# A change to a kernel

A Trainium2 kernel in raw Bass. Each change is traced through the code before it is run; then its result is given, and at the end why.

## The inputs

From the reference program:

~~~python
kernel_name = 'mk_prb_d2_jaxref_r8_11c064'
~~~

The reference program's inputs, by name, type and shape:

~~~text
L0_attn_h: float32 [4, 256, 256]
L0_attn_Wq_c: float32 [256, 64]
L0_attn_Wq_up: float32 [64, 2048]
L0_attn_Wk: float32 [256, 128]
L0_attn_Wv: float32 [256, 128]
L0_attn_W_comp: float32 [4096, 128]
L0_attn_q_norm_w: float32 [128]
L0_attn_k_norm_w: float32 [128]
L0_attn_sink: float32 [16]
L0_attn_Wg: float32 [4, 512, 256]
L0_attn_Wo: float32 [1024, 256]
L0_ffn_sw1: float32 [2, 256, 176]
L0_ffn_sb1: float32 [2, 176]
L0_ffn_sw2: float32 [2, 176, 256]
L0_ffn_sb2: float32 [2, 256]
L0_ffn_rw1: float32 [32, 256, 176]
L0_ffn_rb1: float32 [32, 176]
L0_ffn_rw2: float32 [32, 176, 256]
L0_ffn_rb2: float32 [32, 256]
L0_ffn_router_w: float32 [256, 32]
L0_ffn_router_b: float32 [32]
L1_attn_Wq: float32 [256, 256]
L1_attn_bq: float32 [256]
L1_attn_Wk: float32 [128, 256]
L1_attn_bk: float32 [128]
L1_attn_Wv: float32 [128, 256]
L1_attn_bv: float32 [128]
L1_attn_Wo: float32 [256, 256]
L1_attn_bo: float32 [256]
L1_attn_rand_matrix: float32 [8, 16]
L1_ffn_gate_kernel: float32 [256, 8]
L1_ffn_wi_0: float32 [8, 256, 256]
L1_ffn_wi_1: float32 [8, 256, 256]
L1_ffn_wo: float32 [8, 256, 256]
~~~

## The kernel

This version passes the check below. Parts that the changes do not touch are left out, as marked.

~~~python
from contextlib import ExitStack
import numpy as np
import concourse.bass as bass
from concourse import mybir
F32 = mybir.dt.float32
BF16 = mybir.dt.bfloat16
F16 = mybir.dt.float16
I32 = mybir.dt.int32
U32 = mybir.dt.uint32
ALU = mybir.AluOpType
ACT = mybir.ActivationFunctionType
AX = mybir.AxisListType.X
P = 128
B, S, HID = 4, 256, 256
T = B * S
NT = T // P
KC = HID // P
# ... lines 18 to 24 left out
NSR = P // NSUB
# ... lines 26 to 29 left out
E0, K0, DH, NSH = 32, 6, 176, 2
DHB = DH // 2
W1N, W2N = KC * DH, 2 * HID + 2
SHW = NSH * DH
NSP = -(-SHW // P)
SHL = SHW - (NSP - 1) * P
NW, NXT, NHT = 5, 3, 3
DHR = 96
ROW = HID + 2 * K0
NT0 = T * K0 // P + E0 - 1
H1, D1, HKV, E1, K1, MI = 16, 16, 8, 8, 2, 256
R1 = 8
EW1 = KC * 2 * MI + KC * HID
NT1 = T * K1 // P + E1 - 1
NHK = H1 + HKV
NQK = NHK * D1 // P
HF1 = NHK * R1
HR1 = P // D1 * R1
VRN = HKV * D1 + E1
# ... lines 49 to 61 left out
MAGIC = 1.5 * 2.0 ** 23
def constants():
# ... lines 64 to 79 left out
    c["ident"] = np.eye(P)
    c["before"] = p[:, None] < p[None]
    c["iota"] = np.tile(np.arange(P)[None], (P, 1))
    c["tokens"] = np.arange(NT + 1)[None] * P + p[:, None] + 1
    c["slots"] = np.arange(NT0)[None] * P + p[:, None]
    return {"table_" + k: np.ascontiguousarray(v, dtype=f) for k, v in c.items()}
class Steps:
    def __init__(self, eng, sem, base=0):
        self.eng, self.sem, self.base, self.n = eng, sem, base, 0
    def __call__(self, ins):
        ins.then_inc(self.sem, 1)
        self.n += 1
    def wait(self):
        self.eng.wait_ge(self.sem, self.base + self.n)
    def link(self, ins):
        self(ins)
        self.wait()
def bc(ap, shape):
    return ap.to_broadcast(shape)
def build(nc, a, out):
    ctx = ExitStack()
    sb = lambda name, cols, dt=F32, rows=P: ctx.enter_context(nc.sbuf_tensor(name, [rows, cols], dt))
    sem = lambda name: ctx.enter_context(nc.semaphore(name))
    v3 = lambda ap, n: ap.rearrange("p (a b) -> p a b", a=n)
    with ctx:
# ... lines 105 to 115 left out
        SW2 = sb("shared_w2", NSH * 2 * HID)
        B1S = sb("shared_b1_T", NSP)
        TA = sb("tiles", 3072)
        VA = sb("values", NT * D)
        CKP = sb("block_keys", D, rows=NB * B)
        QCT = sb("qc_T", NT * P)
        KWIN = sb("keys", B * NWIN * NKEY)
        IDN = sb("ident", P)
        WINDOW = sb("window", 3 * NWK)
        BLOCKS = sb("blocks_valid", NWIN * NB)
# ... lines 126 to 132 stand in the diff
        ZERO = sb("zeros", ROW)
        MHALF = sb("minus_half", H)
        RB = sb("router_bias", E0)
        RTW = sb("router_w", KC * E0)
        TOP = sb("top8", NT * 8)
        TOPI = sb("top8_index", NT * 8, U32)
        TOPF = sb("top8_float", NT * 8)
        GATE = sb("gates", NT * K0)
        GSUM = sb("gate_sums", 2 * NT)
        MASKB = sb("chosen_bf16", (NT + 1) * E0, BF16)
        CUMB = sb("chosen_before_bf16", (NT + 1) * E0, BF16)
        START = sb("starts", 4 * E0)
# ... lines 145 to 155 left out
        ps = [ctx.enter_context(nc.psum_tensor(f"bank{i}", [P, 512], F32)) for i in range(8)]
        xn, xnT = XN[:, 0:NT * HID], XN[:, NT * HID:]
        x3, xn3 = v3(X[:, :], NT), v3(xn, NT)
        xnT3 = v3(xnT, KC)
# ... lines 160 to 175 left out
        assert o1 - KC * 2 * D >= (E1 - 1) * EW1
        base = E1 * EW1
# ... lines 178 to 186 left out
        YG = cut1(TPB * K0 * HID)
# ... lines 188 to 193 left out
        WOS = cut1(H // 2 * HID)
        KRAW, KTMP = VWS[:, 0:NT * D], VWS[:, NT * D:2 * NT * D]
        BEFORE = TA[:, 0:P]
        def route_room(layer):
            room, n = (PBS, NT * K0 * E0) if layer == 0 else (WC, NT * K1 * E1)
            return room[:, 0:n], room[:, n:2 * n], room[:, 2 * n:2 * n + NT * E0], room[:, 2 * n + NT * E0:2 * n + 2 * NT * E0]
        def slots_float(layer):
            return route_room(layer)[2][:, 0:NT * K0]
        gs3 = v3(GS[:, :], NT)
        GY, SLOTID = MASKB[:, 0:2 * NT0].bitcast(F32), CUMB[:, 0:2 * NT0].bitcast(F32)
# ... lines 204 to 230 stand in the diff
            ONEH, PROD, LOGIT, CUM = route_room(layer)
            SLOTF = slots_float(layer)
            g3 = v3(GATE[:, 0:NT * K], NT)
            gates = gs3[:, :, 0:K0] if layer == 0 else g3
            pr = PROD[:, 0:NT * K * E].rearrange("p (t k e) -> p t k e", t=NT, k=K)
            oh = ONEH[:, 0:NT * K * E].rearrange("p (t k e) -> p t k e", t=NT, k=K)
            dve.wait_ge(gates_exp, layer + 1)
            st.link(nc.vector.reduce_sum(GSUM[:, 0:NT], g3, AX))
            st.link(nc.vector.reciprocal(GSUM[:, NT:], GSUM[:, 0:NT]))
            st(nc.vector.tensor_tensor(gates, g3, bc(GSUM[:, NT:].unsqueeze(2), [P, NT, K]), ALU.mult))
            dve.wait_ge(rank_ok, layer + 1)
            n = START[:, 0:E]
            st.link(nc.vector.tensor_scalar(n, bank[:, NT * E:(NT + 1) * E], 1.0 / P,
                                            (P - 1.0) / P - 0.5 + 0.5 / P, ALU.mult, ALU.add))
            st.link(nc.vector.tensor_scalar(n, n, MAGIC, -MAGIC, ALU.add, ALU.add))
            if layer == 0:
                st.link(nc.vector.tensor_scalar(n, n, 1.0, None, ALU.max))
            st.link(nc.vector.memset(START[:, E0:E0 + E], 1.0))
            st.link(nc.vector.tensor_tensor_scan(START[:, 2 * E0:2 * E0 + E], START[:, E0:E0 + E], n, 0.0,
                                                 ALU.mult, ALU.add))
            st.link(nc.vector.tensor_tensor(n, START[:, 2 * E0:2 * E0 + E], n, ALU.subtract))
            st.link(nc.vector.tensor_scalar(START[:, E0:E0 + E], n, float(P), None, ALU.mult))
            st.link(nc.vector.tensor_tensor(v3(CUM[:, 0:NT * E], NT), v3(bank[:, 0:NT * E], NT),
                                            bc(START[:, E0:E0 + E].unsqueeze(1), [P, NT, E]), ALU.add))
            for t in range(NT):
                st(nc.vector.tensor_tensor(pr[:, t], oh[:, t],
                                           bc(CUM[:, t * E:(t + 1) * E].unsqueeze(1), [P, K, E]), ALU.mult))
            st.wait()
            if layer == 0:
                nc.vector.tensor_reduce(gs3[:, :, K0:], pr, AX, ALU.add).then_inc(slots_ok, 1)
                dve.wait_ge(slots_ok, 1)
# ... lines 262 to 268 stand in the diff
        mt = [mroom[:, K0 * (P + NT0) + i * K0 * NT0:K0 * (P + NT0) + (i + 1) * K0 * NT0] for i in range(2)]
        MAPPS, EXPPS = 320, 400
        def map_dve_start(dve, st):
            slots = gs3[:, :, K0:]
# ... lines 273 to 294 stand in the diff
            for k in range(K0):
                ins = nc.tensor.matmul(ps[3][:, MAPPS:MAPPS + NT0], ma[t % 2][:, k * P:(k + 1) * P], mb[t % 2][:, k * NT0:(k + 1) * NT0],
                                       start=(t + k == 0), stop=(t == NT - 1 and k == K0 - 1))
            ins.then_inc(map_ps, 1)
        def map_dve_end(dve):
            dve.wait_ge(map_ps, NT)
            m = ps[3][:, MAPPS:MAPPS + NT0]
            nc.vector.tensor_scalar(GY, m, 0.0, TOK[:, NT:NT + 1], ALU.is_equal, ALU.mult).then_inc(pad_ok, 1)
            dve.wait_ge(pad_ok, 1)
            nc.vector.scalar_tensor_tensor(out=MAP[:, :], in0=m, scalar=-1.0, in1=GY, op0=ALU.add, op1=ALU.add).then_inc(map_ok, 1)
            nc.vector.tensor_scalar(TEX[0:1, :], ps[3][0:1, EXPPS:EXPPS + NT0], -1.0, None, ALU.add).then_inc(slots_ok, 1)
        def rank_pe(pe, E, bank, layer):
            pe.wait_ge(chosen, layer + 1)
            nc.tensor.matmul(bank[:, 0:(NT + 1) * E], BEFOREB[:, :], MASKB[:, 0:(NT + 1) * E], start=True, stop=False)
            for t in range(NT):
                later = bank[:, (t + 1) * E:(NT + 1) * E].rearrange("p (n e) -> p n e", e=E)
                ins = nc.tensor.matmul(later, ONESB[:, :], bc(MASKB[:, t * E:(t + 1) * E].unsqueeze(1), [P, NT - t, E]),
                                       start=False, stop=(t == NT - 1))
            ins.then_inc(rank_ok, 1)
        def layernorm_stats(dve, st, tiles):
            mv = v3(MV[:, :], NT)
            for t in tiles:
                st(nc.vector.bn_stats(STAT[:, 6 * t:6 * t + 6], x3[:, t, :]))
            st.wait()
            for t in tiles:
                ins = nc.vector.bn_aggr(mv[:, t, :], STAT[:, 6 * t:6 * t + 6])
                if t < tiles[-1]:
                    st(ins)
            ins.then_inc(ln_stats, 1)
        def layernorm_dve(dve, st, n, tiles):
# ... lines 325 to 327 left out
            for t in tiles:
                nc.vector.tensor_scalar(xn3[:, t, :], x3[:, t, :], mv[:, t, 0:1], RSTD[:, t:t + 1],
                                        ALU.subtract, ALU.mult).then_inc(xn_ok, 1)
        def layernorm_pool(pool, n, tiles):
            r = RSTD[:, tiles[0]:tiles[-1] + 1]
            pool.wait_ge(ln_stats, n)
            nc.gpsimd.tensor_scalar(r.unsqueeze(2), v3(MV[:, :], NT)[:, tiles[0]:tiles[-1] + 1, 1:2], LN_EPS, None,
                                    ALU.add).then_inc(ln_var, 1)
            pool.wait_ge(ln_var, n)
            nc.gpsimd.tensor_tensor(r, r, MHALF[:, 0:len(tiles)], ALU.pow).then_inc(ln_rstd, 1)
# ... lines 338 to 345 left out
        rw13 = v3(RW[:, 0:base], E1)
# ... lines 347 to 352 left out
        ld_e1, ld_w1, ld_s1 = (sem(n) for n in ("ld_experts1", "ld_attn1", "ld_small1"))
        init1 = sem("sums1_laid")
        x1t_ps, x1t_sb = sem("b_xT_psum"), sem("b_xT_sbuf")
        dve2 = sem("dve2")
        es_ok = sem("sink_exp")
        vw_ld = [sem(f"a_values_loaded{i}") for i in range(2)]
        (q_ps, q_ev, qsq, qss, qpow, q_mul, q_rot, qn, t_ps, t_sb, s_ps, th, s_rd, e_sb, pn, csub, cexp, cn,
         pt_ps, pt_sb, pv_ps, ao_sb, opg, op_sb, summed) = (
            sem("a_" + n) for n in (
# ... lines 362 to 364 left out
        added = [sem(f"sums_added{i}") for i in range(2)]
        sum_ld = [sem(f"sums_loaded{i}") for i in range(2)]
# ... lines 367 to 377 left out
        def load_values(sp, b, i):
# ... lines 379 to 382 left out
            lo = max(i - 2, 0) * NSR
            n = min(NWK, P - lo) if lo < P else 0
            if n:
                sp.dma_start(vw[0:n, i, :], VA[lo:lo + n, b * TPB * D:(b * TPB + 1) * D]).then_inc(vw_ld[b % 2], 16)
            if n < NWK:
                lo2 = max(lo - P, 0)
                sp.dma_start(vw[n:NWK, i, :], VA[lo2:lo2 + NWK - n, (b * TPB + 1) * D:(b * TPB + 2) * D]).then_inc(vw_ld[b % 2], 16)
        def up_queries(pe, t, j):
# ... lines 391 to 395 left out
            for lo in range(0, 512, HID):
                for i in range(2):
                    rows = slice(i * QC, (i + 1) * QC)
                    ins = nc.tensor.matmul(ps[QBANK[i]][:, lo:lo + HID], QCT[rows, t * P:(t + 1) * P], WQ[rows, j * 512 + lo:j * 512 + lo + HID],
                                           start=True, stop=True)
            ins.then_inc(q_ps, 1)
        def turn_queries(pe, t, k):
# ... lines 403 to 415 left out
            for h in range(4):
                ins = nc.tensor.transpose(ps[QBANK[(k + 1) % 2]][:, h * P:(h + 1) * P], q3[:, 4 * QORDER[k] + h, :], IDN[:, :])
# ... lines 418 to 433 left out
        def turn_probs(pe, t, s):
# ... lines 435 to 438 left out
            for hg in range(NG):
                ins = nc.tensor.transpose(ps[turned_bank(t, s)][0:NKEY, hg * P:(hg + 1) * P], PB[:, t % 2, s * NG + hg, :], IDN[:, :])
# ... lines 441 to 519 left out
        def take_queries(act, t, j, i):
# ... lines 521 to 526 left out
            nc.scalar.activation(SQ[:, k * 512:(k + 1) * 512], ps[QBANK[i]][:, :], ACT.Square)
            nc.scalar.activation(QB[t % 2][:, k * 512:(k + 1) * 512], ps[QBANK[i]][:, :], ACT.Copy).then_inc(q_ev, 1)
        def take_queries_T(act, t, k):
            act.wait_ge(t_ps, t * NG + k + 1)
            nc.scalar.activation(qt4[:, :, 4 * QORDER[k]:4 * QORDER[k] + 4, :].transpose([0, 2, 1, 3]),
                                 ps[QBANK[(k + 1) % 2]][:, :].rearrange("p (h s r) -> p h s r", h=4, s=NSUB), ACT.Copy).then_inc(t_sb, 1)
        def probs(act, t, s):
# ... lines 534 to 537 left out
            nc.scalar.activation(pb, v3(ps[2][:, 0:NG * NKEY], NG)[:, :, 0:NWK], ACT.Tanh, scale=SCALE / CAP).then_inc(th, 1)
            act.wait_ge(th, u + 1)
            nc.scalar.activation(pb, pb, ACT.Exp, scale=CAP).then_inc(e_sb, 1)
# ... lines 541 to 545 left out
        def probs_T(act, t, s):
# ... lines 547 to 549 left out
            nc.scalar.activation(PTB[s % 2][0:NKEY, :], ps[turned_bank(t, s)][0:NKEY, :], ACT.Copy).then_inc(pt_sb, 1)
        def outs(act, t, s):
# ... lines 552 to 554 left out
            nc.scalar.activation(ao4[:, :, s, :], v3(ps[out_bank(t, s)][:, :], H), ACT.Copy).then_inc(ao_sb, 1)
        def take_folded(act, i):
            act.wait_ge(wf_ps, i + 1)
            nc.scalar.activation(WC[:, 2 * i * HID:2 * (i + 1) * HID], ps[FOLDB[i % 2]][:, :], ACT.Copy).then_inc(wf_sb, 1)
# ... lines 559 to 593 left out
        def opening_norm(dve, st, hf):
            mv = v3(MV[:, :], NT)
            tiles = range(hf * NT // 2, (hf + 1) * NT // 2)
            for t in tiles:
# ... lines 598 to 601 left out
            for t in tiles:
                st(nc.vector.bn_aggr(mv[:, t, :], STAT[:, 6 * t:6 * t + 6]))
            st.wait()
            r = RSTD[:, tiles[0]:tiles[-1] + 1]
            st.link(nc.vector.tensor_scalar(r.unsqueeze(2), mv[:, tiles[0]:tiles[-1] + 1, 1:2], LN_EPS, None, ALU.add))
            st.link(inverse_root(st, r, len(tiles)))
            for t in tiles:
                nc.vector.tensor_scalar(xn3[:, t, :], x3[:, t, :], mv[:, t, 0:1], RSTD[:, t:t + 1],
                                        ALU.subtract, ALU.mult).then_inc(xn_ok, 1)
# ... lines 611 to 621 left out
        def query_rotate(dve, t, j):
# ... lines 623 to 636 left out
            nc.vector.tensor_tensor(x1, x1, tmp[1], ALU.subtract).then_inc(q_rot, 1)
# ... lines 638 to 667 left out
        def blocks_sub(dve, st, t):
# ... lines 669 to 672 left out
            st(nc.vector.tensor_tensor(CM[:, 32:48], SINK[:, 16:32], CM[:, 16:32], ALU.subtract))
            st.wait()
            nc.vector.tensor_tensor(cb, cb, bc(CM[:, 16:32].unsqueeze(2), [P, 16, NB]), ALU.subtract).then_inc(csub, 1)
# ... lines 676 to 722 left out
        ld_x, warm = [sem(f"ld_x{b}") for b in range(B)], sem("warm")
        ld_c, ld_rt, ld_sh, ld_aw, ld_cp, ld_wg, ld_ct = (
            sem(n) for n in ("ld_const", "ld_router", "ld_shared", "ld_attn_w", "ld_comp", "ld_wg", "ld_attn_tables"))
        x_st = sem("normed_stored")
        const_set = sem("const_set")
        dve1 = sem("dve1")
        xt_ps, xt_sb = sem("xT_psum"), sem("xT_sbuf")
        lg_ps = sem("logit_psum")
        sh_ps, sh_sb, so_ps, so_sb = (sem(n) for n in ("shared_h_psum", "shared_h_sbuf", "shared_o_psum", "shared_o_sbuf"))
        wf_ps, wf_sb = (sem(n) for n in ("fold_psum", "fold_sbuf"))
        kv_ps, kv_sb, qc_ps, qc_sb, ck_ps = (
            sem(n) for n in ("kv_psum", "kv_sbuf", "qc_psum", "qc_sbuf", "ck_psum"))
        kss, krr, kn_r, kt_ps, kt_sb = (sem(n) for n in ("k_squares", "k_rms", "k_normed", "kT_psum", "kT_sbuf"))
        css, crr, ck_r, kvp = (sem(n) for n in ("ck_squares", "ck_rms", "ck_ready", "pool_k"))
        sink_ok = sem("sinks_laid")
        wkv3, wqc3 = v3(WKV, KC), v3(WQC, KC)
        wcp3 = v3(WCP, M * KC)
        sw1 = v3(SW1[:, :], KC)
        sw2 = v3(SW2[:, 0:NSP * HID], NSP)
        va3 = v3(VA[:, :], NT)
        HF = T // 2
        sh3 = v3(QT[:, 0:NSP * HF], NSP)
        SHN = [P] * (NSP - 1) + [SHL]
        kraw3 = v3(KRAW, NT)
        N_WARM = 12
        N_C, N_AW = 16 * 4, 16 * 5
        gathered = [sem(f"tile_gathered{i}") for i in range(4)]
        gate_ok, gs_st = sem("gate_of_slot"), sem("gates_stored")
        zero_set, zero0 = sem("zero_set"), sem("zero0_done")
        ld, stq, (xT_ps, xT_sb, h_ps, h_sb, hT_ps, hT_sb, y_ps, y_sb, mid) = (
            [sem(f"tile_loaded{i}") for i in range(NW)], [sem(f"tile_stored{i}") for i in range(2)],
            [sem("tile_" + n) for n in ("xT_psum", "xT_sbuf", "h_psum", "h_sbuf", "hT_psum", "hT_sbuf", "y_psum", "y_sbuf", "silu")])
        def tile_experts(sp, g, n):
            return nc.values_load_multi_w_load_instructions(
                TEX[0:1, g:g + n], [mybir.EngineType.SP], min_val=0, max_val=E0 - 1,
                skip_runtime_bounds_check_because="a count of the experts that start at a tile or before, less one")[1]
# ... lines 759 to 778 left out
        def gate_dve(dve, g):
            if g < NT0:
                dve.wait_ge(gathered[g % 4], 16 * (g // 4 + 1))
                gates, slots = xt0[g % 4][:, HID:HID + K0], xt0[g % 4][:, HID + K0:]
                nc.vector.scalar_tensor_tensor(out=slots, in0=slots, scalar=SLOTID[:, g:g + 1], in1=gates,
                                               op0=ALU.is_equal, op1=ALU.mult, accum_out=GY[:, g:g + 1]).then_inc(gate_ok, 1)
        SHARED_UP, SHARED_DOWN = (4, 5, 4, 4, 0, 2), (0, 1, 0, 2)
        def expert_pe(pe, i):
            g = i
            if g < NT0:
                pe.wait_ge(gathered[g % 4], 16 * (g // 4 + 1))
                wait(pe, xT_sb, g)
                for k in range(KC):
                    ins = nc.tensor.transpose(ps[1][:, k * P:(k + 1) * P], xt0[g % 4][:, k * P:(k + 1) * P], IDN[:, :])
# ... lines 793 to 811 left out
        def expert_act(act, i):
            g = i
            if g < NT0:
# ... lines 815 to 817 left out
                nc.scalar.activation(xT0[g % NXT], ps[1][:, 0:HID], ACT.Copy).then_inc(xT_sb, 1)
            g = i - 2
            if 0 <= g < NT0:
# ... lines 821 to 824 left out
                nc.scalar.activation(hT[0:DHB, 0:P], ps[5][0:DHB, 0:P], ACT.Relu, bias=b1[:, 0:1])
                nc.scalar.activation(hT[0:DHB, P:2 * P], ps[5][0:DHB, P:2 * P], ACT.Relu, bias=b1[:, 1:2]).then_inc(hT_sb, 1)
            g = i - 4
            if g >= 0:
# ... lines 829 to 832 left out
                nc.scalar.activation(yt0[g % 4], ps[3][:, 0:HID], ACT.Copy, scale=GY[:, g:g + 1]).then_inc(y_sb, 1)
        def in_ring(tiles, length, r):
            return (tiles + length - 1 - r) // length * 16
        def turn_tokens(pe, t):
            pe.wait_ge(xn_ok, NT + t + 1)
            wait(pe, x1t_sb, t - 1)
            for k in range(KC):
                ins = nc.tensor.transpose(ps[t % 2][:, k * P:(k + 1) * P], xn3[:, t, k * P:(k + 1) * P], IDN[:, :])
            ins.then_inc(x1t_ps, 1)
        def take_tokens(act, t):
            act.wait_ge(x1t_ps, t + 1)
            nc.scalar.activation(xnT3[:, :, t * P:(t + 1) * P], v3(ps[t % 2][:, 0:HID], KC), ACT.Copy).then_inc(x1t_sb, 1)
# ... lines 845 to 860 left out
        NSL = NT * K1
# ... lines 862 to 867 left out
        NAK = HR1 + NHK
        ANG, ANGK = [WQ[:, NQK * HALF:], KWIN[:, 2 * NQK * HALF:]], [QT[:, NQK * HALF:], PTB[0]]
        QKB, ANGB, VRB, HB = (3, 5, 0), (4, 6, 0, 7), (2, 4, 6), (3, 5)
        VR_TILES = (range(0, 3), range(3, 6), range(6, NT))
        MAPC = 128
        x1_st, hst, hld = sem("normed1_stored"), sem("b_heads_stored"), [sem(f"b_heads_loaded{b}") for b in range(B)]
        part_ok = sem("first_sums_added")
        sum1_ld, f_ok, f_st = [[sem(f"sums1_loaded{i}_{b}") for b in range(B)] for i in range(2)], sem("f_combined"), sem("f_stored")
        (qk_ps, qk_sq, qk_rp, vr_ps, vr_ok, ang_ps, at_sb, an_ps, ssum, root, u_ok, apart, sines, squared, o_ok, oT_ps, oT_sb, ao_ps, ao_rd) = (
            sem("b_" + n) for n in (
                "qk_psum", "qk_squares", "qk_turned", "v_psum", "v_ready", "angles_psum", "angles_sbuf", "anglesT_psum", "square_sums", "roots", "turns",
                "differences", "sines", "sines_squared", "outs", "oT_psum", "oT_sbuf", "proj", "proj_read"))
        def queries_keys(pe, hf, c):
# ... lines 881 to 885 left out
            for k in range(KC):
                ins = nc.tensor.matmul(ps[QKB[c]][:, :], WQK[:, k, c * P:(c + 1) * P], xnT3[:, k, hf * HALF:(hf + 1) * HALF],
                                       start=(k == 0), stop=(k == KC - 1))
            ins.then_inc(qk_ps, 1)
        def square_qk(act, hf, c):
            act.wait_ge(qk_ps, hf * NQK + c + 1)
            nc.scalar.activation(QSQ[hf][:, c * HALF:(c + 1) * HALF], ps[QKB[c]][:, :], ACT.Square, bias=BQK[:, c:c + 1]).then_inc(qk_sq, 1)
# ... lines 893 to 898 left out
        def angles(pe, hf):
# ... lines 900 to 907 left out
            for c in range(NQK):
                if c < 2:
                    nc.tensor.matmul(ps[1][0:HR1, :], (rcos, rsin)[c], block((QCOS, QSIN)[c], 2), start=(c == 0), stop=(c == 1))
                lo = HR1 + (NQK - 1 - c) * P // D1
                ins = nc.tensor.matmul(ps[1][HR1:, :], BONES[:, lo:lo + HR1], block(QSQ, c), start=(c == 0), stop=(c == NQK - 1))
            ins.then_inc(ang_ps, 1)
        def take_angles(act, hf):
            for i, (bank, room, rows) in enumerate(((ps[7], ANG[hf], P), (ps[1], ANGK[hf], NAK))):
                act.wait_ge(ang_ps, 2 * hf + i + 1)
                nc.scalar.activation(room[0:rows, :], bank[0:rows, :], ACT.Copy).then_inc(at_sb, 1)
        def turn_angles(pe, i):
            pe.wait_ge(at_sb, 2 * (i // 2 + 1))
            for j in range(2):
                cols = slice((2 * i + j) % (NT // 2) * P, ((2 * i + j) % (NT // 2) + 1) * P)
                lo = j * (P + NAK)
                nc.tensor.transpose(ps[ANGB[i]][:, lo:lo + P], ANG[i // 2][:, cols], IDN[:, :])
                ins = nc.tensor.transpose(ps[ANGB[i]][:, lo + P:lo + P + NAK], ANGK[i // 2][0:NAK, cols], IDN[0:NAK, 0:NAK])
            ins.then_inc(an_ps, 1)
        def values_router(pe, t):
# ... lines 927 to 929 left out
            for k in range(KC):
                ins = nc.tensor.matmul(ps[VRB[t // 3]][:, t % 3 * VRN:(t % 3 + 1) * VRN], xnT3[:, k, t * P:(t + 1) * P], wvr3[:, k, :],
                                       start=(k == 0), stop=(k == KC - 1))
            ins.then_inc(vr_ps, 1)
        def take_values(dve, st, i):
            tiles = VR_TILES[i]
            n = len(tiles)
            dve.wait_ge(vr_ps, tiles[-1] + 1)
            got = v3(ps[VRB[i]][:, 0:n * VRN], n)
            st(nc.vector.tensor_copy(v3(route_room(1)[2][:, 0:NT * E1], NT)[:, tiles[0]:tiles[-1] + 1, :], got[:, :, HKV * D1:]))
            nc.vector.tensor_tensor(va3[:, tiles[0]:tiles[-1] + 1, :], got[:, :, 0:HKV * D1],
                                    bc(BV.unsqueeze(1), [P, n, HKV * D1]), ALU.add).then_inc(vr_ok, 1)
        def map1_dve(dve, st):
            slots = slots_float(1)[:, 0:NSL]
            st.link(nc.vector.tensor_scalar(MTILE1, slots, 1.0 / P, 0.5 / P - 0.5, ALU.mult, ALU.add))
            st.link(nc.vector.tensor_scalar(MTILE1, MTILE1, MAGIC, -MAGIC, ALU.add, ALU.add))
            st(nc.vector.scalar_tensor_tensor(out=MPOS1, in0=MTILE1, scalar=-float(P), in1=slots, op0=ALU.mult, op1=ALU.add))
            st.link(nc.vector.tensor_tensor(v3(MT1, NSL), bc(IOTA[:, 0:NT1].unsqueeze(1), [P, NSL, NT1]),
                                            bc(MTILE1.unsqueeze(2), [P, NSL, NT1]), ALU.is_equal))
            mtg = v3(MTG1, NSL)
            st(nc.vector.tensor_tensor(mtg[:, :, 0:NT1].rearrange("p (t k) n -> p t k n", t=NT), MT1.rearrange("p (t k n) -> p t k n", t=NT, k=K1),
                                       bc(TOK[:, 0:NT].unsqueeze(2).unsqueeze(3), [P, NT, K1, NT1]), ALU.mult))
            st(nc.vector.tensor_tensor(mtg[:, :, NT1:], v3(MT1, NSL), bc(GATE[:, 0:NSL].unsqueeze(2), [P, NSL, NT1]), ALU.mult))
            st.wait()
            nc.vector.tensor_tensor(v3(MA1, NSL), bc(IOTA[:, :].unsqueeze(1), [P, NSL, P]),
                                    bc(MPOS1.unsqueeze(2), [P, NSL, P]), ALU.is_equal).then_inc(map_a, 1)
        def map1_experts(dve, st):
            ge = AO[0:1, 1200:1200 + NT1 * E1].rearrange("p (i e) -> p i e", i=NT1)
            st.link(nc.vector.tensor_tensor(ge, bc(IOTA[0:1, 0:NT1].unsqueeze(2), [1, NT1, E1]),
                                            bc(START[0:1, 0:E1].unsqueeze(1), [1, NT1, E1]), ALU.is_ge))
            st.link(nc.vector.reduce_sum(AO[0:1, 1200 + NT1 * E1:1200 + NT1 * E1 + NT1], ge, AX))
            nc.vector.tensor_scalar(TEX1, AO[0:1, 1200 + NT1 * E1:1200 + NT1 * E1 + NT1], -1.0, None, ALU.add).then_inc(slots_ok, 1)
# ... lines 962 to 967 left out
        def map1_dve_end(dve, st):
# ... lines 969 to 971 left out
            st.link(nc.vector.tensor_scalar(GPAD, m, 0.0, TOK[:, NT:NT + 1], ALU.is_equal, ALU.mult))
# ... lines 973 to 985 left out
        def experts1(pe, i):
# ... lines 987 to 989 left out
            return dict(zip(g, nc.values_load_multi_w_load_instructions(
                TEX[0:1, g[0]:g[-1] + 1], [mybir.EngineType.PE], min_val=0, max_val=E1 - 1,
                skip_runtime_bounds_check_because="a count of the experts that start at a tile or before, less one")[1]))
        def expert1_pe(pe, i, e):
            g = i
            if g < NT1:
# ... lines 996 to 1000 left out
                for k in range(KC):
                    ins = nc.tensor.transpose(ps[2][:, k * P:(k + 1) * P], xt1[g % 4][:, k * P:(k + 1) * P], IDN[:, :])
# ... lines 1003 to 1015 left out
            if 0 <= g < NT1:
# ... lines 1017 to 1020 left out
                for k in range(KC):
                    ins = nc.tensor.transpose(ps[4][:, k * P:(k + 1) * P], hs1[g % 3][:, k * P:(k + 1) * P], IDN[:, :])
# ... lines 1023 to 1032 left out
        def expert1_act(act, i):
            g = i
            if g < NT1:
                act.wait_ge(xT_ps, NT0 + g + 1)
                wait(act, h_ps, g - 2)
                nc.scalar.activation(xT1[g % 3], ps[2][:, 0:HID], ACT.Copy).then_inc(xT_sb, 1)
# ... lines 1039 to 1045 left out
            if 0 <= g < NT1:
# ... lines 1047 to 1049 left out
                nc.scalar.activation(hT1[g % 2], ps[4][:, 0:MI], ACT.Copy).then_inc(hT_sb, 1)
            g = i - 5
            if g >= 0:
# ... lines 1053 to 1055 left out
                nc.scalar.activation(yt1[g % 4], ps[1][:, 0:HID], ACT.Copy, scale=GY1[:, g:g + 1]).then_inc(y_sb, 1)
# ... lines 1057 to 1082 left out
        def turns(dve, st, i):
# ... lines 1084 to 1087 left out
            st.link(nc.vector.tensor_scalar(WHOLE[i % 2], TURN[i % 2], MAGIC, -MAGIC, ALU.add, ALU.add))
            nc.vector.tensor_tensor(U[:, i * 2 * HF1:(i + 1) * 2 * HF1], TURN[i % 2], WHOLE[i % 2], ALU.subtract).then_inc(u_ok, 1)
        def differences(dve, t):
            u = v3(U, NT * NHK)[:, t * NHK:(t + 1) * NHK, :]
            dve.wait_ge(u_ok, t // 2 + 1)
            nc.vector.tensor_tensor(DIFF[t % 2].rearrange("p (h k e) -> p h k e", h=H1, k=HKV),
                                    bc(u[:, 0:H1].unsqueeze(2), [P, H1, HKV, R1]),
                                    bc(u[:, H1:].unsqueeze(1), [P, H1, HKV, R1]), ALU.subtract).then_inc(apart, 1)
        def sines_of(act, t):
            act.wait_ge(apart, t + 1)
            nc.scalar.activation(DIFF[t % 2], DIFF[t % 2], ACT.Sin, scale=3.1415925).then_inc(sines, 1)
        def squares_of(act, t):
            act.wait_ge(sines, t + 1)
            nc.scalar.activation(DIFF[t % 2], DIFF[t % 2], ACT.Square).then_inc(squared, 1)
# ... lines 1102 to 1113 left out
        def turn_heads(pe, b):
# ... lines 1115 to 1117 left out
            for j in range(TPB):
                for k in range(KC):
                    t = b * TPB + j
                    ins = nc.tensor.transpose(ps[HEADB[b % 2]][:, (j * KC + k) * P:(j * KC + k + 1) * P],
                                              VIN[:, t * HID + k * P:t * HID + (k + 1) * P], IDN[:, :])
            ins.then_inc(oT_ps, 1)
        def take_heads(act, b):
            act.wait_ge(oT_ps, b + 1)
            wait(act, ao_ps, b - 1)
            nc.scalar.activation(OT[b % 2], ps[HEADB[b % 2]][:, :], ACT.Copy).then_inc(oT_sb, 1)
# ... lines 1128 to 1140 left out
        def layer1_pe(pe):
# ... lines 1142 to 1152 left out
            rank_pe(pe, E1, ps[2], 1)
# ... lines 1154 to 1168 left out
            pe.wait_ge(ld_e1, 16 * 3 * KC * E1)
# ... lines 1170 to 1180 left out
        def layer1_act(act):
# ... lines 1182 to 1186 left out
            nc.scalar.activation(GATE[:, 0:NSL], GATE[:, 0:NSL], ACT.Exp).then_inc(gates_exp, 1)
# ... lines 1188 to 1209 left out
        def layer1_dve(dve, st):
# ... lines 1211 to 1219 left out
            dve.wait_ge(t_ps, NT * NG)
            layernorm_dve(dve, st, 1, TILES1[0])
            layernorm_dve(dve, st, 2, TILES1[1])
            take_out(dve, NT - 1)
            dve.wait_ge(op_sb, NT)
            layernorm_stats(dve, st, TILES1[2])
            for b in range(2):
                dve.wait_ge(vw_ld[b], 16 * N_VW * 2)
            take_values(dve, st, 0)
            layernorm_dve(dve, st, 3, TILES1[2])
# ... lines 1230 to 1235 stand in the diff
            route_dve_slots(dve, st, E1, K1, ps[2], 1)
            map1_dve(dve, st)
            map1_experts(dve, st)
            rope_qk(dve, 1, 0)
            rope_qk(dve, 1, 1)
            square_sums(dve, st, 0)
            rope_qk(dve, 1, 2)
            map1_dve_end(dve, st)
            norms(dve, st, 0)
            turns(dve, st, 0)
# ... lines 1246 to 1265 left out
            for i in range(2):
                r = (NT0 + NT1 + i) % 2
                for b in range(B):
                    dve.wait_ge(sum1_ld[r][b], 16)
                    if i:
                        dve.wait_ge(part_ok, b + 1)
                    x, y = (z[:, b * TPB * HID:(b + 1) * TPB * HID] for z in (X[:, :], SUMS1[r]))
                    nc.vector.tensor_tensor(x, x, y, ALU.add).then_inc(f_ok if i else part_ok, 1)
        with nc.Block() as block:
            @block.sync
# ... lines 1276 to 1282 stand in the diff
                sp.dma_start(SW1[:, :], a["shared_in"]).then_inc(ld_sh, 16)
                sp.dma_start(SW2[:, 0:NSP * HID], a["shared_out"]).then_inc(ld_sh, 16)
                sp.dma_start(B1S[:, :], a["shared_b1"]).then_inc(ld_sh, 16)
                sp.dma_start(WQC, a["w_qc"]).then_inc(ld_aw, 16)
                sp.dma_start(WKV, a["w_kv"]).then_inc(ld_aw, 16)
                sp.dma_start(KW[:, 0:2], a["norm_w"]).then_inc(ld_aw, 16)
                sp.dma_start(KWR, a["L0_attn_k_norm_w"].partition_broadcast(NB * B)).then_inc(ld_aw, 16)
                sp.dma_start(SINK[:, 0:H], a["L0_attn_sink"].partition_broadcast(P)).then_inc(ld_aw, 16)
                sp.dma_start(WCP, a["w_comp"]).then_inc(ld_cp, 16)
                for i in range(2):
# ... lines 1293 to 1375 left out
                for e1 in (0, 1, 2, 3, 4, E1 - 1):
                    for k in range(KC):
                        load_expert1(e1, k)
                for tiles in (range(NT - 1), range(NT - 1, NT)):
                    lo, hi = tiles[0], tiles[-1] + 1
                    sp.wait_ge(xn_ok, NT + hi)
                    sp.dma_start(xn1[lo * P:hi * P, :].rearrange("(t p) d -> p t d", p=P), xn3[:, lo:hi, :]).then_inc(x1_st, 16)
# ... lines 1383 to 1400 left out
                    sp.wait_ge(f_ok, b + 1)
                    sp.dma_start(rows[b], x3[:, b * TPB:(b + 1) * TPB, :]).then_inc(f_st, 16)
                sp.wait_ge(f_st, 16 * B)
            @block.gpsimd
            def _(pool):
                nc.gpsimd.memset(ZERO[:, :], 0.0).then_inc(zero_set, 1)
                pool.wait_ge(zero_set, 1)
                ready = Steps(pool, const_set)
                ready.link(nc.gpsimd.memset(MHALF[:, :], -0.5))
                ready.link(nc.gpsimd.memset(ONESB[:, :], 1.0))
# ... lines 1411 to 1416 stand in the diff
                gather_tile(pool, 0)
                gather_tile(pool, 1)
                pool.wait_ge(kss, 1)
                nc.gpsimd.tensor_scalar(RR[:, 0:NT], SSQ[:, 0:NT], 1.0 / D, RMS_EPS, ALU.mult, ALU.add).then_inc(kvp, 1)
                pool.wait_ge(kvp, 1)
                nc.gpsimd.tensor_tensor(RR[:, NT:2 * NT], RR[:, 0:NT], MHALF[:, 0:NT], ALU.pow).then_inc(krr, 1)
                gather_tile(pool, 2)
                gather_tile(pool, 3)
                pool.wait_ge(css, 1)
                nc.gpsimd.tensor_scalar(CM[0:NB * B, 1:2], CM[0:NB * B, 0:1], 1.0 / D, RMS_EPS, ALU.mult, ALU.add).then_inc(kvp, 1)
# ... lines 1427 to 1434 left out
                for n, tiles in enumerate(TILES1):
                    layernorm_pool(pool, n + 1, tiles)
# ... lines 1437 to 1448 left out
            def _(act):
                for t in range(NT):
                    act.wait_ge(xt_ps, t + 1)
                    nc.scalar.activation(xnT3[:, :, t * P:(t + 1) * P], v3(ps[t % 2][:, 0:HID], KC), ACT.Copy).then_inc(xt_sb, 1)
                act.wait_ge(ld_sh, 48)
                act.wait_ge(const_set, 3)
                def shared_relu(i):
                    c = i % NSP
                    act.wait_ge(sh_ps, i + 1)
                    if i == NSP:
                        act.wait_ge(so_ps, 2)
                    nc.scalar.activation(sh3[0:SHN[c], c, :], ps[SHARED_UP[i]][0:SHN[c], :], ACT.Relu,
                                         bias=B1S[0:SHN[c], c:c + 1]).then_inc(sh_sb, 1)
                def take_kv(i):
                    act.wait_ge(kv_ps, i + 1)
                    kv = v3(ps[6 + i % 2][:, :], 2)
                    nc.scalar.activation(kraw3[:, 2 * i:2 * i + 2, :], kv[:, :, 0:D], ACT.Copy)
                    nc.scalar.activation(va3[:, 2 * i:2 * i + 2, :], kv[:, :, D:2 * D], ACT.Copy).then_inc(kv_sb, 1)
                for i in range(NSP):
                    shared_relu(i)
                act.wait_ge(gates_sub, 1)
                nc.scalar.activation(GATE[:, :], GATE[:, :], ACT.Exp).then_inc(gates_exp, 1)
                act.wait_ge(xn_ok, NT)
                act.dma_start(xn0[0:T, 0:HID].rearrange("(t p) d -> p t d", p=P), xn3).then_inc(x_st, 16)
                for n in range(2):
                    act.wait_ge(qc_ps, n + 1)
                    nc.scalar.activation(QCT[:, n * 512:(n + 1) * 512], ps[4 + n][:, :], ACT.Copy).then_inc(qc_sb, 1)
# ... lines 1476 to 1489 left out
                act.wait_ge(sink_ok, 1)
                nc.scalar.activation(CM[:, 104:112], SINK[:, 32:40], ACT.Exp).then_inc(es_ok, 1)
                for g in range(FIRST_STEP, LAST_STEP):
                    attention_act(act, g)
                last_values_act(act)
                layer1_act(act)
            @block.vector
            def _(dve):
                st = Steps(dve, dve1)
                for hf in range(2):
# ... lines 1500 to 1509 stand in the diff
                    dve.wait_ge(so_ps, i + 1)
                    x = X[:, 2 * i * HID:2 * (i + 1) * HID]
                    nc.vector.scalar_tensor_tensor(out=x, in0=ps[SHARED_DOWN[i]][:, :], scalar=1.0 / NSH,
                                                   in1=x, op0=ALU.mult, op1=ALU.add).then_inc(so_sb, 1)
                map_dve_start(dve, st)
                map_dve(dve, 0)
                map_dve(dve, 1)
                for t in range(2, NT):
                    if t < 4:
                        shared_add(t - 2)
# ... lines 1520 to 1539 left out
                st(nc.vector.tensor_tensor(k1, tmp[0], tmp[1], ALU.subtract))
# ... lines 1541 to 1583 left out
                    nc.vector.tensor_scalar(kwin[:, b, :, NWK:NKEY], bc(c3[:, b, :].unsqueeze(1), [P, NWIN, NB]), KW[:, 0:1], None,
                                            ALU.mult).then_inc(kt_sb, 1)
                shared_add(3)
                for i in (4, 5):
                    gate_dve(dve, i)
                nc.vector.tensor_copy(GSUM[:, 0:1], SINK[:, 32:33]).then_inc(sink_ok, 1)
                dve.wait_ge(es_ok, 1)
                st(nc.vector.tensor_copy(v3(SINK[:, 32:48], NSUB), bc(CM[:, 108:112].unsqueeze(1), [P, NSUB, NG])))
                st.link(nc.vector.tensor_copy(v3(SINK[:, 48:64], NSUB), bc(CM[:, 104:108].unsqueeze(1), [P, NSUB, NG])))
                for g in range(FIRST_STEP, LAST_STEP):
                    attention_dve(dve, st, g)
# ... lines 1595 to 1600 stand in the diff
                ins.then_inc(warm, 1)
                pe.wait_ge(ld_c, N_C)
                for hf in range(2):
                    tiles = range(hf * NT // 2, (hf + 1) * NT // 2)
                    for t in tiles:
                        pe.wait_ge(xn_ok, t + 1)
                        if t >= 2:
                            pe.wait_ge(xt_sb, t - 1)
                        for k in range(KC):
                            ins = nc.tensor.transpose(ps[t % 2][:, k * P:(k + 1) * P], xn3[:, t, k * P:(k + 1) * P], IDN[:, :])
                        ins.then_inc(xt_ps, 1)
                    pe.wait_ge(ld_rt, 32)
                    for t in tiles:
                        pe.wait_ge(xt_sb, t + 1)
# ... lines 1615 to 1629 stand in the diff
                        for c in range(NSP):
# ... lines 1631 to 1637 stand in the diff
                pe.wait_ge(sh_sb, NSP)
                pe.wait_ge(const_set, 3)
                shared_down(0)
                rank_pe(pe, E0, ps[3], 0)
                shared_down(1)
                pe.wait_ge(ld_aw, N_AW)
                for n in range(2):
                    for k in range(KC):
                        ins = nc.tensor.matmul(ps[4 + n][:, :], wqc3[:, k, :], xnT3[:, k, n * 512:(n + 1) * 512],
                                               start=(k == 0), stop=(k == KC - 1))
                    ins.then_inc(qc_ps, 1)
                pe.wait_ge(qc_sb, 1)
                shared_up(3)
                pe.wait_ge(exp_ok, 1)
                nc.tensor.matmul(ps[3][0:1, EXPPS:EXPPS + NT0], GSUM[:, 0:1], IDN[:, 0:NT0], start=True, stop=True)
                for t in range(NT):
# ... lines 1654 to 1656 left out
                    for k in range(KC):
                        ins = nc.tensor.matmul(ps[6 + t // 2 % 2][:, t % 2 * HID:(t % 2 + 1) * HID], xnT3[:, k, t * P:(t + 1) * P],
# ... lines 1659 to 1662 left out
                for c in range(M * KC):
                    m, k = c // KC, c % KC
                    rows = slice(k * NB * B, (k + 1) * NB * B)
                    ins = nc.tensor.matmul(ps[2][rows, 0:D], xnT3[:, k, m:T:M], wcp3[:, c, :], start=(m == 0), stop=(m == M - 1))
# ... lines 1667 to 1669 left out
                shared_up(4)
                pe.wait_ge(kn_r, 1)
                pe.wait_ge(sh_sb, 4)
                for hf in range(2):
                    for i in range(NT // 2):
                        ins = nc.tensor.transpose(ps[4 + 2 * hf][:, i * P:(i + 1) * P], kraw3[:, hf * NT // 2 + i, :], IDN[:, :])
# ... lines 1676 to 1680 left out
                shared_up(5)
# ... lines 1682 to 1685 left out
                nc.tensor.transpose(ps[7][:, 0:B * NB], CKP[:, :], IDN[0:B * NB, 0:B * NB]).then_inc(kt_ps, 1)
# ... lines 1687 to 1701 left out
def arrange(x):
# ... lines 1703 to 1708 left out
    so = np.zeros((NSP * P, HID), f)
    so[0:SHW] = g("ffn_sw2").reshape(SHW, HID)
    so[SHW:SHW + NSH] = g("ffn_sb2")
    c["shared_out"] = rows(so, NSP)
    c["shared_b1"] = np.pad(g("ffn_sb1").reshape(SHW), (0, NSP * P - SHW)).reshape(NSP, P).T
    c["experts_in"] = g("ffn_rw1").reshape(E0, KC, P, DH).transpose(0, 2, 1, 3).reshape(E0, P, KC * DH)
    eo = np.zeros((E0, DHR, W2N), f)
    eo[:, 0:DHB, 0:2 * HID] = g("ffn_rw2").reshape(E0, 2, DHB, HID).transpose(0, 2, 1, 3).reshape(E0, DHB, 2 * HID)
    eo[:, DHB, HID:2 * HID] = g("ffn_rb2")
    eo[:, 0:DHB, 2 * HID:] = g("ffn_rb1").reshape(E0, 2, DHB).transpose(0, 2, 1)
# ... lines 1719 to 1750 left out
~~~

## The check

Each version is built for the chip and then run in the instruction-level simulator with its race detector on. The run must end, and the outputs must be finite and agree with the reference within bounds. A version can fail by a data race, a semaphore race, a deadlock, NaN or inf, wrong values, a read of memory that it has not written, or a refusal by the build. The simulator fills memory that was never written with NaN and refuses most reads of bytes that still belong to an earlier tile.

## Change 1, to the kernel above

~~~diff
--- before.py
+++ after.py
@@ -126,7 +126,7 @@
         BEFOREB = sb("before_bf16", P, BF16)
         ONESB = sb("ones_bf16", P, BF16)
         IOTA = sb("iota", P)
-        TOK = sb("tokens", NT + 1)
+        TOK = sb("tokens", 2 * NT + 1)
         GS = sb("gates_slots", NT * 2 * K0)
         MAP = sb("token_of_slot", NT0, I32)
         ROPE0 = sb("rope0", 2 * TPB * HR)
@@ -204,27 +204,28 @@
         MTILE, MPOS = CM[:, 0:NT * K0], CM[:, NT * K0:2 * NT * K0]
         ln_stats, ln_var, ln_rstd, xn_ok = (sem("norm_" + n) for n in ("stats", "var", "rstd", "done"))
         chosen, rank_ok, gates_sub, gates_exp, slots_ok = (sem("route_" + n) for n in ("chosen", "rank", "gates_sub", "gates_exp", "slots"))
-        def route_dve(dve, st, E, K, layer):
+        def choose_dve(dve, st, E, K, layer, tiles):
             ONEH, PROD, LOGIT, CUM = route_room(layer)
             lg, tp, ti = v3(LOGIT[:, 0:NT * E], NT), v3(TOP[:, :], NT), v3(TOPI[:, :], NT)
-            tf, g3 = v3(TOPF[:, :], NT), v3(GATE[:, 0:NT * K], NT)
+            tf, lo, hi = v3(TOPF[:, :], NT), tiles[0], tiles[-1] + 1
             oh = ONEH[:, 0:NT * K * E].rearrange("p (t k e) -> p t k e", t=NT, k=K)
-            pr = PROD[:, 0:NT * K * E].rearrange("p (t k e) -> p t k e", t=NT, k=K)
-            for t in range(NT):
+            for t in tiles:
                 st(nc.vector.max(tp[:, t, :], lg[:, t, :]))
             st.wait()
-            for t in range(NT):
+            for t in tiles:
                 st(nc.vector.max_index(ti[:, t, :], tp[:, t, :], lg[:, t, :]))
             st.wait()
-            st.link(nc.vector.tensor_copy(TOPF[:, :], TOPI[:, :]))
-            for t in range(NT):
+            st.link(nc.vector.tensor_copy(tf[:, lo:hi, :], ti[:, lo:hi, :]))
+            for t in tiles:
                 st(nc.vector.tensor_tensor(oh[:, t], bc(IOTA[:, 0:E].unsqueeze(1), [P, K, E]),
                                            bc(tf[:, t, 0:K].unsqueeze(2), [P, K, E]), ALU.is_equal))
             st.wait()
-            st(nc.vector.memset(MASKB[:, NT * E:(NT + 1) * E], 0.0))
-            st.link(nc.vector.tensor_reduce(v3(CUM[:, 0:NT * E], NT),
-                                            ONEH[:, 0:NT * K * E].rearrange("p (t k e) -> p t e k", t=NT, k=K),
+            st.link(nc.vector.tensor_reduce(v3(CUM[:, 0:NT * E], NT)[:, lo:hi, :],
+                                            ONEH[:, lo * K * E:hi * K * E].rearrange("p (t k e) -> p t e k", t=hi - lo, k=K),
                                             AX, ALU.add))
+        def route_dve(dve, st, E, K, layer):
+            CUM, g3, tp = route_room(layer)[3], v3(GATE[:, 0:NT * K], NT), v3(TOP[:, :], NT)
+            st.link(nc.vector.memset(MASKB[:, NT * E:(NT + 1) * E], 0.0))
             nc.vector.tensor_copy(MASKB[:, 0:NT * E], CUM[:, 0:NT * E]).then_inc(chosen, 1)
             nc.vector.tensor_tensor(g3, tp[:, :, 0:K], bc(tp[:, :, 0:1], [P, NT, K]), ALU.subtract).then_inc(gates_sub, 1)
         def route_dve_slots(dve, st, E, K, bank, layer):
@@ -262,7 +263,7 @@
             else:
                 st.link(nc.vector.tensor_reduce(v3(SLOTF[:, 0:NT * K], NT), pr, AX, ALU.add))
         map_a, map_b, map_c, map_ps, map_ok = (sem("map_" + n) for n in ("places", "tiles", "tokens", "psum", "done"))
-        exp_ok, pad_ok = sem("expert_counts"), sem("map_pads")
+        exp_ok, pad_ok, map_t, map_q = sem("expert_counts"), sem("map_pads"), sem("map_tiles_of_slots"), sem("map_squares")
         mroom = PBS[:, 0:2 * NT * K0 * E0]
         ma = [mroom[:, i * K0 * P // 2:(i + 1) * K0 * P // 2].bitcast(F16) for i in range(2)]
         mb = [mroom[:, K0 * P + i * K0 * NT0 // 2:K0 * P + (i + 1) * K0 * NT0 // 2].bitcast(F16) for i in range(2)]
@@ -273,22 +274,27 @@
             st.link(nc.vector.tensor_scalar(START[:, 3 * E0:], START[:, 0:E0], TOK[:, 0:1], None, ALU.is_lt))
             nc.vector.reduce_sum(GSUM[:, 0:1], START[:, 3 * E0:], AX).then_inc(exp_ok, 1)
             st.link(nc.vector.tensor_scalar(v3(MTILE, NT), slots, 1.0 / P, 0.5 / P - 0.5, ALU.mult, ALU.add))
-            st.link(nc.vector.tensor_scalar(MTILE, MTILE, MAGIC, -MAGIC, ALU.add, ALU.add))
+            nc.vector.tensor_scalar(MTILE, MTILE, MAGIC, -MAGIC, ALU.add, ALU.add).then_inc(map_t, 1)
+            dve.wait_ge(map_t, 1)
             st.link(nc.vector.scalar_tensor_tensor(out=v3(MPOS, NT), in0=v3(MTILE, NT), scalar=-float(P), in1=slots, op0=ALU.mult, op1=ALU.add))
         def map_dve(dve, t):
             k = slice(t * K0, (t + 1) * K0)
             if t >= 2:
-                dve.wait_ge(map_c, t - 1)
                 dve.wait_ge(map_ps, t - 1)
-            nc.vector.tensor_tensor(v3(mt[t % 2], K0), bc(IOTA[:, 0:NT0].unsqueeze(1), [P, K0, NT0]),
-                                    bc(MTILE[:, k].unsqueeze(2), [P, K0, NT0]), ALU.is_equal).then_inc(map_b, 1)
             nc.vector.tensor_tensor(v3(ma[t % 2], K0), bc(IOTA[:, :].unsqueeze(1), [P, K0, P]),
                                     bc(MPOS[:, k].unsqueeze(2), [P, K0, P]), ALU.is_equal).then_inc(map_a, 1)
+        def map_pool(pool, t):
+            if t >= 2:
+                pool.wait_ge(map_c, t - 1)
+            nc.gpsimd.tensor_tensor(v3(mt[t % 2], K0), bc(IOTA[:, 0:NT0].unsqueeze(1), [P, K0, NT0]),
+                                    bc(MTILE[:, t * K0:(t + 1) * K0].unsqueeze(2), [P, K0, NT0]), ALU.subtract).then_inc(map_b, 1)
         def map_act(act, t):
             act.wait_ge(map_b, t + 1)
+            nc.scalar.activation(mt[t % 2], mt[t % 2], ACT.Square).then_inc(map_q, 1)
+            act.wait_ge(map_q, t + 1)
             if t >= 2:
                 act.wait_ge(map_ps, t - 1)
-            nc.scalar.activation(mb[t % 2], mt[t % 2], ACT.Copy, scale=TOK[:, t:t + 1]).then_inc(map_c, 1)
+            nc.scalar.activation(mb[t % 2], mt[t % 2], ACT.Relu, scale=TOK[:, NT + 1 + t:NT + 2 + t], bias=TOK[:, t:t + 1]).then_inc(map_c, 1)
         def map_pe(pe, t):
             pe.wait_ge(map_a, t + 1)
             pe.wait_ge(map_c, t + 1)
@@ -1230,6 +1236,7 @@
             take_values(dve, st, 1)
             take_values(dve, st, 2)
             st.wait()
+            choose_dve(dve, st, E1, K1, 1, range(NT))
             route_dve(dve, st, E1, K1, 1)
             for c in range(NQK):
                 rope_qk(dve, 0, c)
@@ -1276,7 +1283,7 @@
             def _(sp):
                 for b in range(B):
                     sp.dma_start(x3[:, b * TPB:(b + 1) * TPB, :], a["L0_attn_h"][b].rearrange("(j p) d -> p j d", p=P)).then_inc(ld_x[b], 16)
-                for t, n in ((IDN[:, :], "ident"), (BEFORE, "before"), (IOTA[:, :], "iota"), (TOK[:, :], "tokens")):
+                for t, n in ((IDN[:, :], "ident"), (BEFORE, "before"), (IOTA[:, :], "iota"), (TOK[:, 0:NT + 1], "tokens")):
                     sp.dma_start(t, a["table_" + n]).then_inc(ld_c, 16)
                 sp.dma_start(RTW[:, :], a["router_w0"]).then_inc(ld_rt, 16)
                 sp.dma_start(RB[:, :], a["L0_ffn_router_b"].partition_broadcast(P)).then_inc(ld_rt, 16)
@@ -1411,6 +1418,10 @@
                 ready.link(nc.gpsimd.memset(sh3[SHL:P, NSP - 1, :], 1.0))
                 for i in range(NHT):
                     ready.link(nc.gpsimd.memset(hT0[i][64:96, P:2 * P], 1.0))
+                pool.wait_ge(ld_c, N_C)
+                pool.wait_ge(map_t, 1)
+                for t in range(NT):
+                    map_pool(pool, t)
                 pool.wait_ge(map_ok, 1)
                 pool.wait_ge(x_st, 16)
                 pool.wait_ge(gs_st, 48)
@@ -1500,10 +1511,14 @@
                     opening_norm(dve, st, hf)
                 dve.wait_ge(ld_c, N_C)
                 st(nc.vector.tensor_copy(BEFOREB[:, :], BEFORE))
-                dve.wait_ge(lg_ps, 1)
+                st(nc.vector.tensor_scalar(TOK[:, NT + 1:], TOK[:, 0:NT], -1.0, None, ALU.mult))
                 dve.wait_ge(ld_rt, 32)
-                st.link(nc.vector.tensor_tensor(v3(route_room(0)[2], NT), v3(ps[2][:, 0:NT * E0], NT),
-                                                bc(RB[:, :].unsqueeze(1), [P, NT, E0]), ALU.add))
+                for hf in range(2):
+                    lo, hi = hf * NT // 2, (hf + 1) * NT // 2
+                    dve.wait_ge(lg_ps, hf + 1)
+                    st.link(nc.vector.tensor_tensor(v3(route_room(0)[2], NT)[:, lo:hi, :], v3(ps[2][:, 0:NT * E0], NT)[:, lo:hi, :],
+                                                    bc(RB[:, :].unsqueeze(1), [P, NT // 2, E0]), ALU.add))
+                    choose_dve(dve, st, E0, K0, 0, range(lo, hi))
                 route_dve(dve, st, E0, K0, 0)
                 route_dve_slots(dve, st, E0, K0, ps[3], 0)
                 def shared_add(i):
@@ -1595,6 +1610,12 @@
                 layer1_dve(dve, st)
             @block.tensor
             def _(pe):
+                def shared_up(i):
+                    hf, c = i // NSP, i % NSP
+                    for k in range(KC):
+                        ins = nc.tensor.matmul(ps[SHARED_UP[i]][0:SHN[c], :], sw1[:, k, c * P:c * P + SHN[c]],
+                                               xnT3[:, k, hf * HF:(hf + 1) * HF], start=(k == 0), stop=(k == KC - 1))
+                    ins.then_inc(sh_ps, 1)
                 pe.wait_ge(zero_set, 1)
                 for i in range(N_WARM):
                     ins = nc.tensor.matmul(ps[7][:, 0:HID], ZERO[:, 0:P], ZERO[:, 0:HID], start=True, stop=True)
@@ -1615,15 +1636,11 @@
                         for k in range(KC):
                             ins = nc.tensor.matmul(ps[2][:, t * E0:(t + 1) * E0], xnT3[:, k, t * P:(t + 1) * P],
                                                    v3(RTW[:, :], KC)[:, k, :], start=(k == 0), stop=(k == KC - 1))
-                ins.then_inc(lg_ps, 1)
+                    ins.then_inc(lg_ps, 1)
+                    if hf == 0:
+                        pe.wait_ge(ld_sh, 48)
+                        shared_up(0)
                 pe.wait_ge(warm, 1)
-                pe.wait_ge(ld_sh, 48)
-                def shared_up(i):
-                    hf, c = i // NSP, i % NSP
-                    for k in range(KC):
-                        ins = nc.tensor.matmul(ps[SHARED_UP[i]][0:SHN[c], :], sw1[:, k, c * P:c * P + SHN[c]],
-                                               xnT3[:, k, hf * HF:(hf + 1) * HF], start=(k == 0), stop=(k == KC - 1))
-                    ins.then_inc(sh_ps, 1)
                 def shared_down(i):
                     for j in range(2):
                         t, bank = (2 * i + j) % (NT // 2), ps[SHARED_DOWN[i]][:, j * HID:(j + 1) * HID]
@@ -1631,7 +1648,7 @@
                             n = SHN[c] + NSH * (c == NSP - 1)
                             ins = nc.tensor.matmul(bank, sh3[0:n, c, t * P:(t + 1) * P], sw2[0:n, c, :], start=(c == 0), stop=(c == NSP - 1))
                     ins.then_inc(so_ps, 1)
-                for i in range(NSP):
+                for i in range(1, NSP):
                     if i >= 2:
                         pe.wait_ge(sh_sb, i - 1)
                     shared_up(i)
~~~

### Trace

1. Hunks in order.
 - TOK grows from 9 to 17 columns (T = 1024, NT = 8).
 - `route_dve` is split: `choose_dve` takes a tile range over TOP, TOPI, TOPF, ONEH and CUM. `route_dve` keeps the MASKB memset, the `chosen` copy and the gate subtraction.
 - New semaphores are `map_t` and `map_q`.
 - `map_dve_start` increments `map_t`. `map_dve` keeps only `ma`. `map_pool` writes `mt`. `map_act` squares `mt` and applies Relu into `mb`.
 - Layer 1 calls `choose_dve(..., range(NT))` before `route_dve`.
 - The token DMA targets TOK[:, 0:9].
 - GpSimd waits `ld_c` and `map_t`, then runs eight `map_pool` trips.
 - VectorE writes TOK[:, 9:17] and takes logits from bank 2 in two halves.
 - TensorE defines `shared_up` early, increments `lg_ps` per half, and runs `shared_up(0)` between halves. The later loop starts at 1.

2. TOK. `TOK[:, NT + 1:]` is 8 columns and its source `TOK[:, 0:NT]` is 8 columns, after `dve.wait_ge(ld_c, N_C)`. Is it complete before ScalarE reads it? The write counts on dve1. The first `st.link` in the half loop waits for it, and `map_t`, `map_b` and ScalarE follow. Ordered. The growth is 32 bytes per partition.

3. `choose_dve`, layer 0. Trip hf=0 has lo=0, hi=4. Trip hf=1 has lo=4, hi=8. `oh` covers 6*32 = 192 columns per tile, so `ONEH[:, lo*K*E:hi*K*E]` is 0:768, then 768:1536. CUM gets tiles 0..3, then 4..7. Each stage ends in a wait: max, then max_index, then the copy, then is_equal, then the reduce. `route_dve` reads all of CUM and TOP after the second half's link. The memset of MASKB[:, 256:288] is linked before `chosen` rises, so `rank_pe` sees it. In layer 1 (E=8, K=2) the single range covers everything the old loops did. Values agree.

4. Map arithmetic. `mt` = n - tile, then squared. Relu(-tok*d² + tok) is tok at d=0, exactly 0 at |d|=1, and 0 beyond. Tokens are at most 1024, exact in fp16. The function matches the old is_equal times token.

5. Map addresses. NT0 = 48+31 = 79. `ma` takes 0:768, `mb` 768:1242, `mt` 1242:2190, inside a room of 3072. PROD starts at 1536 and overlaps `mt`. Its last reader is the reduce that increments `slots_ok`, and VectorE waits for that before `map_dve_start`. GpSimd's first `mt` write follows `map_t`, so it is ordered.

6. Map semaphores.
 - Trip t=0: GpSimd writes mt[0], map_b=1. ScalarE squares, map_q=1, waits, Relu, map_c=1.
 - Trip t=2: GpSimd waits map_c>=1, so the Relu that read mt[0] is done. ScalarE waits map_ps>=1 before overwriting mb[0].
 - Trip t=7: GpSimd waits map_c>=6, which covers trip 5 on mt[1].
 - `ma` on VectorE waits map_ps>=t-1, the last reader of that slot.
 - The MTILE read by GpSimd was completed at map_t. `map_dve_end` waits map_ps=8, so the printed VectorE work after it cannot overtake the GpSimd reads.
 GpSimd operands are all SBUF, and it has no PSUM operand here. The in-place Square has a wait before its consumer.

7. Could GpSimd's new waits close a cycle? They stand after all six `ready` steps, so `const_set` reaches 6 first. `map_t` needs rank, which needs `const_set`, already served. Closed. On TensorE, `pe.wait_ge(ld_sh, 48)` depends only on SP loads, printed before any compute wait.

8. `shared_up(0)` reads xnT3 columns 0:512. Tiles 0..3 were awaited through `pe.wait_ge(xt_sb, t + 1)` up to 4. It writes bank 4, whose reader `shared_relu(0)` waits sh_ps>=1. The remaining range(1,3) gives i=1 on bank 5, and i=2 on bank 4 after sh_sb>=1. No reuse hazard.

9. Bank 2. The old code raised `lg_ps` once, after all eight tiles, so VectorE read a quiet bank. Now TensorE raises it to 1 after tiles 0..3 (columns 0:128) and later writes tiles 4..7 (columns 128:256) of the same `ps[2]`. VectorE, after `dve.wait_ge(lg_ps, 1)`, reads `v3(ps[2][:, 0:NT * E0], NT)[:, 0:4, :]`. Does anything hold TensorE's second half until that read ends?
 TensorE's waits between are `ld_sh`, `xn_ok` 5..8, `xt_sb`, and `ld_rt`. The `xn_ok` increments come from `opening_norm(dve, st, 1)`, which VectorE issues before its bank 2 read. The `xt_sb` increments come from ScalarE, which waits only on `xt_ps`. None of these increments follows the read.
 The columns are disjoint, so bytes do not clash, but both accesses span all 128 partitions of one bank. The Trainium skill (PSUM — Partial Sum Buffer) states that TensorE writing and VectorE reading the same bank and quadrant at once raises PSUM_COLLISION even at disjoint columns, with no arbitration, and that guarding must be by bank and quadrant.

10. Is overlap realistic? After xn_ok=8 VectorE has only two small instructions (BEFOREB, TOK) before the read. TensorE has the tile 7 transposes, then the tile 4 logits. Both fall in the same short stretch unless the `ld_sh` load is late. Only timing separates them.

11. The second read, after lg_ps>=2, covers finished columns. TensorE's next work shown is on banks 5, 4, 0, then 3 after `chosen`. That one is safe.

12. Remaining places. `start=True` on tile 4 clears written bits over bank 2 but not data, so the first half's values survive. The CM, IOTA and GATE uses hold. Lines 1476 to 1489, which may hold ScalarE's map calls, are left out.

13. Weighing. The map move and the split routing hold in order and value. The one open hazard is the half-wise logit read in bank 2 beside TensorE's unguarded writes to that bank. It exists on every schedule as a missing order, and comes before the routing results. The forecast is a PSUM bank conflict, reported as a data race. The remaining doubt is whether the detector counts disjoint columns that do not meet in time.

Verdict before the run: it fails with a data race (chance of passing: 24 in 100).

### Result

The version failed with a data race.

~~~text
PsumBankConflict: PSUM bank conflict (core 0): PE WRITE(bank2) and the earlier DVE READ(bank2) both use PSUM bank 2, partitions 0-31, and nothing orders them: the earlier instruction is DVE instruction #49 and engine PE is only synchronized with DVE instructions through #46.
Prior Instruction I-4318 : DVE TensorTensor wait:S[logit_psum]>=1 out=[dt.float32@expert_weights_set+15360:[[27648, 128], [1, 128]]] in=[dt.float32@bank2_set:[[512, 128], [1, 128]], dt.float32@router_bias_set:[[32, 128], [0, 4], [1, 32]]] op=AluOpType.add  update:S[dve1]++1
Current Instruction I-6044 :  PE Matmult wait:S[xT_sbuf]>=5 out=[dt.float32@bank2_set+128:[[512, 128], [1, 32]]] in=[dt.float32@router_w_set:[[64, 128], [1, 32]], dt.float32@normed_set+2560:[[4096, 128], [1, 128]]] start_tensor_calc=True stop_tensor_calc=False tile_size=(128, 128) tile_position=(0, 0) 
~~~

## Trying a fix

Step 9 found this: DVE instruction #49 is the first-half logit add behind `logit_psum` >= 1, reading bank 2. The PE Matmult behind `xT_sbuf` >= 5 writes tile 4's columns from 128, while PE is synchronized only through #46. The halves need separate banks or a wait.

~~~diff
--- before.py
+++ after.py
@@ -1517,5 +1517,5 @@
                     lo, hi = hf * NT // 2, (hf + 1) * NT // 2
                     dve.wait_ge(lg_ps, hf + 1)
-                    st.link(nc.vector.tensor_tensor(v3(route_room(0)[2], NT)[:, lo:hi, :], v3(ps[2][:, 0:NT * E0], NT)[:, lo:hi, :],
+                    st.link(nc.vector.tensor_tensor(v3(route_room(0)[2], NT)[:, lo:hi, :], v3(ps[2 + hf][:, 0:NT * E0], NT)[:, lo:hi, :],
                                                     bc(RB[:, :].unsqueeze(1), [P, NT // 2, E0]), ALU.add))
                     choose_dve(dve, st, E0, K0, 0, range(lo, hi))
@@ -1635,5 +1635,5 @@
                         pe.wait_ge(xt_sb, t + 1)
                         for k in range(KC):
-                            ins = nc.tensor.matmul(ps[2][:, t * E0:(t + 1) * E0], xnT3[:, k, t * P:(t + 1) * P],
+                            ins = nc.tensor.matmul(ps[2 + hf][:, t * E0:(t + 1) * E0], xnT3[:, k, t * P:(t + 1) * P],
                                                    v3(RTW[:, :], KC)[:, k, :], start=(k == 0), stop=(k == KC - 1))
                     ins.then_inc(lg_ps, 1)
~~~

Tiles 4 to 7 now go to bank 3, so no TensorE write meets the bank 2 read. Bank 3 is next written by `rank_pe`, after `chosen`, which follows the linked second-half read. No printed earlier TensorE work uses it. Columns, counts and space stay the same. The remaining risk is a fault hidden behind this one, in the map's move to GpSimd or in left-out ScalarE lines. Chance of passing: 86 in 100.

The patched version passed the check.

The pass confirms that the bank conflict is gone and that no second fault shows in the simulator; the patched version was not run on a chip. The patch cures the fault without a new wait: the second half's logits go to bank 3, and the half-wise overlap that the change wanted stays. It takes bank 3 until the second read: only columns 128:256 are written, but the logits span all 128 partitions, so no other engine may use the bank unordered in that time. No other printed place needs mending.

## Why change 1 failed

The deciding rule, from the Trainium skill's PSUM page, is that two engines must be kept apart per bank and quadrant, not per column. Before the change one `ins.then_inc(lg_ps, 1)` after all eight tiles, with VectorE's `dve.wait_ge(lg_ps, 1)`, did that. On a chip an overlap raises PSUM_COLLISION and mostly returns wrong data to the reader, so the fault harms there too, depending on timing.

The trace in hindsight. The forecast was right. Step 9 decided it: it asked what holds TensorE's second half until the read ends, went through the waits in between and found none that follows the read.

The doubt in step 13, whether the detector counts disjoint columns that do not meet in time, is settled: the message says "nothing orders them", so a missing order is enough. Step 12 noted that ScalarE's map calls may stand in left-out lines. The patched version keeps the moved map work and the split routing, and the simulator found no fault in them.

To carry over. When one completion signal is split so that a reader starts on the first part of a PSUM bank, check what orders the producer's remaining writes to that bank after the read, since disjoint columns on the same partitions do not help.
